# A change to a kernel

A Trainium2 kernel in raw Bass. Each change is traced through the code before it is run; then its result is given, and at the end why.

## The inputs

From the reference program:

~~~python
kernel_name = 'mk_prb_d1_jaxref_r4_d80e76'
~~~

The reference program's inputs, by name, type and shape:

~~~text
L0_attn_x: float32 [8, 1024, 256]
L0_attn_Wq: float32 [256, 512]
L0_attn_Wk: float32 [256, 512]
L0_attn_Wv: float32 [256, 256]
L0_attn_Wo: float32 [256, 256]
L0_attn_lambda_q1: float32 [16]
L0_attn_lambda_k1: float32 [16]
L0_attn_lambda_q2: float32 [16]
L0_attn_lambda_k2: float32 [16]
L0_attn_gamma: float32 [256]
L0_attn_beta: float32 [256]
L0_ffn_q_node_w: float32 [15, 256]
L0_ffn_q_node_b: float32 [15]
L0_ffn_q_w1: float32 [16, 256, 64]
L0_ffn_q_b1: float32 [16, 64]
L0_ffn_q_w2: float32 [16, 64, 256]
L0_ffn_q_b2: float32 [16, 256]
L0_ffn_k_node_w: float32 [15, 256]
L0_ffn_k_node_b: float32 [15]
L0_ffn_k_w1: float32 [16, 256, 64]
L0_ffn_k_b1: float32 [16, 64]
L0_ffn_k_w2: float32 [16, 64, 256]
L0_ffn_k_b2: float32 [16, 256]
L0_ffn_v_node_w: float32 [15, 256]
L0_ffn_v_node_b: float32 [15]
L0_ffn_v_w1: float32 [16, 256, 64]
L0_ffn_v_b1: float32 [16, 64]
L0_ffn_v_w2: float32 [16, 64, 256]
L0_ffn_v_b2: float32 [16, 256]
~~~

## The kernel

This version passes the check below. Parts that the changes do not touch are left out, as marked.

~~~python
import math
from contextlib import ExitStack
import numpy as np
import concourse.bass as bass
from concourse import mybir
F32 = mybir.dt.float32
BF16 = mybir.dt.bfloat16
ALU = mybir.AluOpType
ACT = mybir.ActivationFunctionType
AX = mybir.AxisListType
P = 128
BATCH, SEQ, DIM = 8, 1024, 256
KC = DIM // P
TT = SEQ // P
CH = 512
NCH = SEQ // CH
NFFF, LEAVES, NODES, LEAF_W, DEPTH = 3, 16, 15, 64, 4
HID = LEAVES * LEAF_W
HT = HID // P
BIG = 2.0 ** 100
HEADS, HD = 16, 16
PARTS = 4
SETS = BATCH * HEADS // 2
# ... lines 24 to 26 left out
KS = TERMS * HD
KM = KS + 3 * PARTS
RING = 4
STEPS = NCH * TT
SCALE = HD ** -0.5
LN_EPS = 1e-5
# ... lines 33 to 35 left out
    def __init__(self, base):
        self.base, self.at = base, 0
    def take(self, *shape, dt=F32):
        n = int(np.prod(shape))
        words = (n * (2 if dt == BF16 else 4) + 3) // 4
        words = (words + 7) // 8 * 8
        view = self.base[:, self.at:self.at + words]
        self.at += words
        if dt == BF16:
            view = view.bitcast(BF16)
        view = view[:, 0:n]
        if len(shape) > 1:
            names = "abcde"[:len(shape)]
            sizes = {k: v for k, v in zip(names, shape)}
            view = view.rearrange(f"p ({' '.join(names)}) -> p {' '.join(names)}", **sizes)
        return view
class Chain:
    def __init__(self, eng, sem, start=0):
        self.eng, self.sem, self.n = eng, sem, start
    def __call__(self, ins):
        ins.then_inc(self.sem, 1)
        self.n = self.n + 1
        self.eng.wait_ge(self.sem, self.n)
def rstd_newton(nc, link, out, var, guess, tmp):
    link(nc.vector.reciprocal(out, guess))
    link(nc.vector.tensor_tensor(tmp, out, out, ALU.mult))
    link(nc.vector.tensor_tensor(tmp, tmp, var, ALU.mult))
    link(nc.vector.tensor_scalar(tmp, tmp, -0.5, 1.5, ALU.mult, ALU.add))
    link(nc.vector.tensor_tensor(out, out, tmp, ALU.mult))
def ffn_stage(nc, ctx, base, ps, x, w, scratch):
    ar = Arena(base)
# ... lines 67 to 69 left out
    w1 = ar.take(NFFF, KC, HID)
    w2 = ar.take(NFFF, HT, DIM)
# ... lines 72 to 77 left out
    ident = ar.take(P)
# ... lines 79 to 81 left out
    qk = ar.take(2, KC, SEQ)
    v = ar.take(TT, DIM)
    prob = ar.take(2, SEQ)
    probT = ar.take(2, TT, P)
    ffn_out = ar.take(TT, DIM)
# ... lines 87 to 93 stand in the diff
    var_ready, guess_ready, xn_ready = sem("var_ready"), sem("guess_ready"), sem("xn_ready")
# ... lines 95 to 100 stand in the diff
    LINKS = 5 + 1 + 3 * TT
    assert A_PER % 4 == 0 and V_PER % 4 == 0
    units = [(f, c) for f in range(NFFF) for c in range(NCH)]
# ... lines 104 to 112 left out
    v_att = v_first + len(units) * (HT // 2 + 2)
    def bank_a(k):
        return ps[:, (k % 4) * CH:(k % 4) * CH + CH]
# ... lines 116 to 123 stand in the diff
            nc.sync.dma_start(xs, x[0].rearrange("(t p) d -> p t d", p=P)).then_inc(x_in, 16)
            for dst, name in ((nodeT, "nodeT"), (nodeb[0:NFFF * NODES], "nodeb"), (off_leaf, "off_leaf"),
# ... lines 126 to 133 stand in the diff
                sp.wait_ge(ring_a_used, b * A_PER + 2 + 4)
                sp.wait_ge(ring_v_used, b * V_PER + 2 + 4)
                nc.sync.dma_start(scratch["xnT"][b], xnT).then_inc(xnT_out, 16)
                sp.wait_ge(ffn_stored, b * 16)
                nc.sync.dma_start(ffn_out, x[b].rearrange("(t p) d -> p t d", p=P)).then_inc(sum_in, 16)
                sp.wait_ge(ring_v_used, b * V_PER + V_PER + 4)
                nc.sync.dma_start(scratch["ffn"][b].rearrange("(t p) d -> p t d", p=P), ffn_out).then_inc(ffn_stored, 16)
            sp.wait_ge(x_in, 16 * (BATCH + 1))
            sp.wait_ge(xnT_out, 16 * BATCH)
# ... lines 143 to 149 stand in the diff
                    return bank_a(k)
                def take_v(k):
                    pe.wait_ge(ring_v_used, b * V_PER + k + 1)
                    return bank_v(k)
# ... lines 154 to 163 left out
                for c in range(NCH):
                    bank = take_v(v_bits + c)
                    for k in range(KC):
                        last = nc.tensor.matmul(bank[0:NFFF * NODES, :], nodeT[:, k, :],
                                                xnT[:, k, c * CH:(c + 1) * CH], start=k == 0, stop=k == KC - 1)
                    last.then_inc(ring_v_full, 1)
                for c in range(NCH):
                    pe.wait_ge(ring_v_used, b * V_PER + v_bits + c + 1 + 4)
                    nc.tensor.matmul(take_a(a_sel + c), off_count, bits[:, c * CH:(c + 1) * CH],
# ... lines 173 to 178 stand in the diff
                        bank = (take_v if odd else take_a)(k)
                        cols = slice(c * CH, (c + 1) * CH)
                        nc.tensor.matmul(bank, off_leaf[:, f, t, :], bits[:, cols], start=True, stop=False)
                        for kc in range(KC):
                            last = nc.tensor.matmul(bank, w1[:, f, kc, t * P:(t + 1) * P], xnT[:, kc, cols],
                                                    start=False, stop=kc == KC - 1)
                        last.then_inc(ring_v_full if odd else ring_a_full, 1)
# ... lines 186 to 220 left out
                def turn(t):
                    pe.wait_ge(ring_a_used, b * A_PER + a_att + 2 * t + 2 + 4)
                    for h in range(2):
                        bank = take_v(v_prob(t) + h)
                        for q in range(4):
                            kt = 4 * h + q
                            last = nc.tensor.transpose(bank[:, q * P:(q + 1) * P],
                                                       prob[:, t % 2, kt * P:(kt + 1) * P], ident)
# ... lines 229 to 235 stand in the diff
                    last.then_inc(ring_v_full, 1)
                scores(0)
                for t in range(TT):
# ... lines 239 to 250 stand in the diff
                    return bank_a(k)
                act.wait_ge(xnT_out, b * 16)
                for k in range(KC):
                    nc.scalar.activation(xnT[:, k, CH:SEQ], full(k), ACT.Copy).then_inc(ring_a_used, 1)
                for c in range(NCH):
                    nc.scalar.activation(sel[:, c * CH:(c + 1) * CH], full(a_sel + c), ACT.Relu,
                                         scale=-1.0, bias=1.0).then_inc(ring_a_used, 1)
                for u, (f, c) in enumerate(units):
                    for t in range(0, HT, 2):
                        nc.scalar.activation(hid[:, u % 2, t, :], full(a_hid + u * (HT // 2) + t // 2), ACT.Relu,
                                             bias=b1[:, f * HT + t:f * HT + t + 1]).then_inc(ring_a_used, 1)
                act.wait_ge(var_ready, b + 2)
                nc.scalar.activation(guess, var, ACT.Sqrt).then_inc(guess_ready, 1)
                for t in range(TT):
# ... lines 265 to 274 stand in the diff
            def norm_stats(link, bb):
                dve.wait_ge(x_in, bb * 16 + 16)
                for t in range(TT):
                    ins = nc.vector.bn_stats(stats[:, t, :], xs[:, t, :])
                link(ins)
                nc.vector.memset(tmp, 0.0)
                for t in range(TT):
                    ins = nc.vector.bn_aggr(mv[:, t, :], stats[:, t, :])
                link(ins)
                nc.vector.tensor_scalar(var, mv[:, :, 1], LN_EPS, None, ALU.add).then_inc(var_ready, 1)
            def norm_apply(link, bb):
                dve.wait_ge(guess_ready, bb + 1)
                rstd_newton(nc, link, rstd, var, guess, tmp)
                for t in range(TT):
                    ins = nc.vector.tensor_scalar(xn[:, t, :], xs[:, t, :], mv[:, t, 0:1], rstd[:, t:t + 1],
                                                  ALU.subtract, ALU.mult)
                ins.then_inc(xn_ready, 1)
            link0(nc.vector.memset(bits, 1.0))
            nc.vector.memset(rowsum, 0.0).then_inc(ring_a_used, 4)
            nc.vector.memset(rowmax, 0.0).then_inc(ring_v_used, 4)
# ... lines 295 to 301 stand in the diff
                def full(k):
                    dve.wait_ge(ring_v_full, b * V_PER + k + 1)
                    return bank_v(k)
                dve.wait_ge(xnT_out, b * 16)
                for k in range(KC):
                    nc.vector.tensor_copy(xnT[:, k, 0:CH], full(k)).then_inc(ring_v_used, 1)
# ... lines 308 to 333 left out
                def row_max(t):
                    dve.wait_ge(ring_a_full, b * A_PER + a_att + 2 * t + 2)
                    bk = (a_att + 2 * t) % 4 * CH
# ... lines 337 to 342 stand in the diff
                    if t + 1 < TT:
                        row_max(t + 1)
# ... lines 345 to 356 stand in the diff
    rest = ar.take(2, SEQ)
    xnT = ar.take(KC, SEQ)
    wqk = ar.take(KC, 2, P)
# ... lines 360 to 363 left out
    ident = ar.take(P)
# ... lines 365 to 367 left out
    oset = ar.take(TT, P)
# ... lines 369 to 373 left out
    zeros = ar.take(SEQ, dt=BF16)
    lam_in = ar.take(4, HD)
# ... lines 376 to 383 stand in the diff
    slot_in = [sem(f"slot{s}_in") for s in range(RING)]
    oset_stored = sem("oset_stored")
    lam_dots, lam_exps = sem("lam_dots"), sem("lam_exps")
    aux_full, aux_used = sem("aux_full"), sem("aux_used")
    score_full, exp_done = sem("score_full"), sem("exp_done")
    value_done, value_copied, oturned = sem("value_done"), sem("value_copied"), sem("oturned")
    split_ready, oset_ready = sem("split_ready"), sem("oset_ready")
    mparts_ready, shift_ready = sem("mparts_ready"), sem("shift_ready")
    zeros_ready = sem("zeros_ready")
    dchain, pchain = sem("dchain"), sem("pchain")
    score = ps[:, 0:4 * CH].rearrange("p (a b) -> p a b", a=PARTS)
    value_bank = ps[:, 4 * CH:5 * CH]
    AUX = 3
    aux_bank = [ps[:, (5 + n) * CH:(6 + n) * CH] for n in range(AUX)]
# ... lines 398 to 404 stand in the diff
            out += [("v", n) for n in range(len(V_TILES))]
        if step in (1, 2, 3, 4) and s % 2 == 1 and not tail:
            out.append(("qk", step - 1))
        if step == 2 and not (tail and s == 3):
            out.append(("shift", 0))
        if step == 4 and s > 0:
# ... lines 411 to 416 stand in the diff
            out.append(("o", 2))
        return out
    def uses_before(s, step, kind, number, tail=False):
        count = 0
        for s2 in range(RING):
            for step2 in range(STEPS):
                for one in extras(s2, step2, tail):
                    count += 1
                    if (s2, step2, one) == (s, step, (kind, number)):
                        return count
        return count
    MAXIMA = PARTS * TT * NCH
    PROLOGUE = [("qk", 0, n) for n in range(4)] + [("v", 0, n) for n in range(len(V_TILES))] + [("qk", 1, n) for n in range(4)] + \
        [("max", 0, n) for n in range(MAXIMA)] + [("shift", 0, 0)] + [("max", 1, n) for n in range(MAXIMA)]
    PRO = len(PROLOGUE)
    PER_ITER = uses_before(RING, 0, "", 0)
    LAST_V = len(V_TILES) - 1
    assert PER_ITER % AUX == 0
    with nc.Block() as block:
        @block.sync
        def _(sp):
            nc.sync.dma_start(ident, w["ident"]).then_inc(consts_in, 16)
# ... lines 439 to 444 stand in the diff
                nc.sync.dma_start(xnT, scratch["xnT"][t // 4]).then_inc(tile_in, 16)
                nc.sync.dma_start(wqk, w["wqk"][t % 4]).then_inc(tile_in, 16)
                nc.sync.dma_start(wv, w["wv"][t % 4]).then_inc(tile_in, 16)
            def store_split(t):
                sp.wait_ge(split_ready, t * 4 + 4)
# ... lines 450 to 453 left out
            def load_set(t, half, slot):
                for a, parts in enumerate((TERM_Q, TERM_K)):
                    for i, part in enumerate(parts):
                        src = scratch["split"][t, a, part, 64 * half:64 * half + 64, :]
                        nc.sync.dma_start(ring[HD * i:HD * (i + 1), slot, a],
                                          src.rearrange("(j d) t -> d j t", d=HD)).then_inc(slot_in[slot], 16)
# ... lines 460 to 462 left out
            load_set(0, 1, 1)
            sp.wait_ge(aux_used, PROLOGUE.index(("v", 0, LAST_V)) + 1 + AUX)
# ... lines 465 to 471 stand in the diff
                        if not (tail and s == 2):
                            load_set(i * 2 + (s // 2 + 1), 1, (s + 3) % RING)
                        if not tail:
                            sp.wait_ge(aux_used, i * PER_ITER + (PRO + AUX + uses_before(s, 1, "v", LAST_V)))
                            load_tile(i * 2 + (s // 2 + 2))
# ... lines 477 to 488 stand in the diff
                pe.wait_ge(aux_used, k + 1)
            def project_qk(t, number, bank):
                a, c = number // 2, number % 2
                pe.wait_ge(tile_in, t * 48 + 48)
                for kc in range(KC):
                    last = nc.tensor.matmul(aux_bank[bank], wqk[:, kc, a, :], xnT[:, kc, c * CH:(c + 1) * CH],
# ... lines 495 to 532 left out
            def values(i, s, step):
                c, kt = step // TT, step % TT
                pe.wait_ge(exp_done, i * SCORES + (2 * (STEPS * s + step) + 2 + 2))
                if kt == 0:
                    pe.wait_ge(value_copied, i * (2 * RING) + (2 * s + c + 2))
                for j in range(PARTS):
                    last = nc.tensor.matmul(value_bank[32 * j:32 * j + 32, :],
# ... lines 540 to 546 stand in the diff
                    project_qk(n, number, k % AUX)
                elif kind == "v":
                    project_v(number, k % AUX)
# ... lines 550 to 555 left out
            def body(i, tail):
                k = 0
                for s in range(RING):
                    for step in range(STEPS):
# ... lines 560 to 562 left out
                        for n, (kind, number) in enumerate(todo + [("", 0)]):
# ... lines 564 to 577 left out
                            if kind == "v":
                                project_v(number, bank)
                            elif kind == "qk":
# ... lines 581 to 586 stand in the diff
                                if number == 0:
                                    pe.wait_ge(slot_in[(s + 2) % RING], i * 192 + 192 * (1 + (s + 2) // RING))
                                row_scores(number, (s + 2) % RING, bank)
# ... lines 590 to 593 left out
        def _(act):
# ... lines 595 to 600 left out
            def body(i):
                for s in range(RING):
                    for step in range(STEPS):
                        g = STEPS * s + step
                        act.wait_ge(value_done, i * (STEPS * RING) + (g + 1))
                        for h in range(2):
                            act.wait_ge(score_full, i * SCORES + (2 * g + h + 1))
                            nc.scalar.activation(prob[:, step % 2, 2 * h:2 * h + 2, :], score[:, 2 * h:2 * h + 2, :],
                                                 ACT.Exp, scale=SCALE).then_inc(exp_done, 1)
                        if step == TT:
# ... lines 611 to 616 stand in the diff
        @block.gpsimd
        def _(pool):
            def split_rest(t, used):
                for number in range(4):
                    a, c = number // 2, number % 2
                    cols = slice(c * CH, (c + 1) * CH)
                    pool.wait_ge(aux_used, used(number))
                    nc.gpsimd.tensor_tensor(split[:, a, 1, cols], rest[:, a, cols], zeros[:, 0:CH], ALU.add
                                            ).then_inc(pchain, 1)
# ... lines 626 to 633 stand in the diff
                last.then_inc(shift_ready, 1)
            pool.wait_ge(zeros_ready, 1)
# ... lines 636 to 638 left out
            def body(i, tail):
                def used(s, step, kind, number):
                    return i * PER_ITER + (PRO + AUX + uses_before(s, step, kind, number, tail))
# ... lines 642 to 651 stand in the diff
        @block.vector
        def _(dve):
            link = Chain(dve, dchain)
            nc.vector.memset(lam[:, 0:1], 0.0).then_inc(aux_used, AUX)
            nc.vector.memset(sign[:, :, 0], 1.0).then_inc(exp_done, 2)
            nc.vector.memset(sign[:, :, 2], 1.0).then_inc(value_done, 2)
# ... lines 658 to 663 stand in the diff
            dve.wait_ge(lam_loaded, 64)
            for n in range(2):
                link(nc.vector.tensor_tensor(lam_prod, lam_in[:, 2 * n], lam_in[:, 2 * n + 1], ALU.mult))
                ins = nc.vector.tensor_reduce(lam_dot[:, n:n + 1], lam_prod, AX.X, ALU.add)
# ... lines 668 to 675 left out
            def full(k):
                dve.wait_ge(aux_full, k + 1)
# ... lines 678 to 701 left out
            def read_shift(n, bank):
                dve.wait_ge(shift_ready, n)
                nc.vector.tensor_copy(mrow[KS:KM, :], aux_bf16[bank][KS:KM, :]).then_inc(aux_used, 1)
            def read_o(link, i, s, c, k, bank):
                src = aux_bank[bank].rearrange("p (q j d) -> p q j d", q=4, j=PARTS)
                link(nc.vector.reciprocal(linv, src[:, :, :, HD]))
                link(nc.vector.tensor_tensor(linv, linv, sign, ALU.mult))
                nc.vector.tensor_tensor(omul, src[:, :, :, 0:HD], linv.unsqueeze(3).to_broadcast([P, 4, PARTS, HD]),
# ... lines 710 to 716 stand in the diff
            for k, (kind, n, number) in enumerate(PROLOGUE):
                full(k)
                if kind == "qk":
# ... lines 720 to 722 left out
                elif kind == "shift":
                    read_shift(n, k % AUX)
                else:
# ... lines 726 to 735 stand in the diff
                link = Chain(dve, dchain, i * per_iter + links_before)
                k = 0
                for s in range(RING):
                    for step in range(STEPS):
                        for kind, number in extras(s, step, tail):
                            at = i * PER_ITER + (PRO + k)
# ... lines 742 to 745 left out
                                read_v(number, (s // 2 + 1) % 2, bank)
                            elif kind == "qk":
# ... lines 748 to 754 stand in the diff
                                if number == MAXIMA - 1:
                                    split_max(link, at + 1 + AUX)
# ... lines 757 to 880 stand in the diff
        side = leaf >> depth & 1
        path.append((cur, side))
# ... lines 883 to 895 left out
def build(nc, args):
    with ExitStack() as ctx:
        scratch = {
# ... lines 899 to 911 stand in the diff
    att = {k[len("L0_attn_"):]: v for k, v in a.items() if k.startswith("L0_attn_")}
    ffn = [{k[len("L0_ffn_q_"):]: v for k, v in a.items() if k.startswith(f"L0_ffn_{f}_")} for f in "qkv"]
    def chunks(m):
        return m.reshape(-1, P, m.shape[1]).transpose(1, 0, 2)
# ... lines 916 to 923 left out
    return {
# ... lines 925 to 928 left out
        "lq1": att["lambda_q1"], "lk1": att["lambda_k1"], "lq2": att["lambda_q2"], "lk2": att["lambda_k2"],
        "gamma": att["gamma"], "beta": att["beta"],
# ... lines 931 to 937 stand in the diff
        "off_count": count.astype(bf16),
# ... lines 939 to 946 left out
    arrays, args = {}, {}
    for name, value in laid_out(inputs).items():
        value = np.ascontiguousarray(value)
        arrays[f"in_{name}"] = value
        args[name] = nc.dram_tensor(f"in_{name}", value.shape, mybir.dt.from_np(value.dtype),
                                    kind="ExternalInput").ap()
# ... lines 953 to 956 left out
~~~

## The check

Each version is built for the chip and then run in the instruction-level simulator with its race detector on. The run must end, and the outputs must be finite and agree with the reference within bounds. A version can fail by a data race, a semaphore race, a deadlock, NaN or inf, wrong values, a read of memory that it has not written, or a refusal by the build. The simulator fills memory that was never written with NaN and refuses most reads of bytes that still belong to an earlier tile. The race detector takes semaphore waits and drains, with what follows from them, as order. Queue order serves between TensorE's matmuls and transposes, except in the row-tile case below; on another engine it does not order a compute instruction's write after an earlier compute instruction's read, whatever the distance. It also counts as data races, when nothing orders them, two engines on one PSUM bank and 32-partition quadrant, reads included; two matmuls from different row tiles of one tiling mode into one bank and quadrant; and two Pool instructions in which different Q7 cores both read or both write the same 16 partitions, the cores being counted from each operand's start partition. A wait on an engine's compute instruction covers its earlier compute instructions. Most reads of SBUF or PSUM bytes last written under another tensor's name are refused, padding included.

## Change 1, to the kernel above

~~~diff
--- before.py
+++ after.py
@@ -87,7 +87,7 @@
     stats = ar.take(TT, 6)
     mv = ar.take(TT, 2)
     var, guess, rstd, tmp = ar.take(TT), ar.take(TT), ar.take(TT), ar.take(TT)
-    rowmax, nbias, rowsum, rinv = ar.take(2, 1), ar.take(2, 1), ar.take(2, 1), ar.take(2, 1)
+    rowmax, nbias, rowsum, rinv = ar.take(2, 1), ar.take(2, 1), ar.take(TT, 1), ar.take(2, 1)
     def sem(name):
         return ctx.enter_context(nc.semaphore("f_" + name))
     weights_in, x_in, xnT_out, ffn_stored = sem("weights_in"), sem("x_in"), sem("xnT_out"), sem("ffn_stored")
@@ -95,6 +95,7 @@
     ring_a_full, ring_a_used = sem("ring_a_full"), sem("ring_a_used")
     ring_v_full, ring_v_used = sem("ring_v_full"), sem("ring_v_used")
     sum_in = sem("sum_in")
+    w_in = [sem(f"w{f}_in") for f in range(NFFF)]
     nbias_ready, dchain = sem("nbias_ready"), sem("dchain")
     A_PER = 2 + 2 + NFFF * NCH * HT // 2 + 2 * TT
     V_PER = 2 + 2 + NFFF * NCH * (HT // 2 + 2) + 3 * TT
@@ -116,8 +117,10 @@
     def bank_v(k):
         return ps[:, (4 + k % 4) * CH:(4 + k % 4) * CH + CH]
     def v_prob(t):
-        return v_att + 3 * t
-    N_W = 10
+        return v_att + 2 * t + max(t - 1, 0)
+    def v_value(t):
+        return v_prob(t + 1) + 2 if t < TT - 1 else v_value(t - 1) + 1
+    N_SMALL = 7
     with nc.Block() as block:
         @block.sync
         def _(sp):
@@ -126,8 +129,8 @@
                               (off_count, "off_count"), (ident, "ident"), (b1, "b1"), (b2, "b2")):
                 nc.sync.dma_start(dst, w[name]).then_inc(weights_in, 16)
             for f in range(NFFF):
-                nc.sync.dma_start(w1[:, f], w["w1"][f]).then_inc(weights_in, 16)
-            nc.sync.dma_start(w2, w["w2"]).then_inc(weights_in, 16)
+                nc.sync.dma_start(w1[:, f], w["w1"][f]).then_inc(w_in[f], 16)
+                nc.sync.dma_start(w2[:, f], w["w2"][f]).then_inc(w_in[f], 16)
             with sp.Fori(0, BATCH) as b:
                 sp.wait_ge(xn_ready, b + 1)
                 nc.sync.dma_start(xs, x[(b + 1) % BATCH].rearrange("(t p) d -> p t d", p=P)).then_inc(x_in, 16)
@@ -143,7 +146,7 @@
             sp.wait_ge(ffn_stored, 16 * BATCH)
         @block.tensor
         def _(pe):
-            pe.wait_ge(weights_in, 16 * (N_W + 1))
+            pe.wait_ge(weights_in, 16 * N_SMALL)
             with pe.Fori(0, BATCH) as b:
                 def take_a(k):
                     pe.wait_ge(ring_a_used, b * A_PER + k + 1)
@@ -173,6 +176,7 @@
                                      start=True, stop=True).then_inc(ring_a_full, 1)
                 def hidden(u):
                     f, c = units[u]
+                    pe.wait_ge(w_in[f], 32)
                     for t in range(HT):
                         odd = t % 2
                         k = t // 2 + (v_hid(u) if odd else a_hid + u * (HT // 2))
@@ -229,7 +233,7 @@
                         last.then_inc(ring_v_full, 1)
                 def values(t):
                     pe.wait_ge(ring_v_used, b * V_PER + v_prob(t) + 2 + 4)
-                    bank = take_v(v_prob(t) + 2)
+                    bank = take_v(v_value(t))
                     for kt in range(TT):
                         last = nc.tensor.matmul(bank[:, 0:DIM], probT[:, t % 2, kt, :], v[:, kt, :],
                                                 start=kt == 0, stop=kt == TT - 1)
@@ -239,12 +243,14 @@
                     if t + 1 < TT:
                         scores(t + 1)
                     turn(t)
-                    values(t)
+                    if t > 0:
+                        values(t - 1)
+                values(TT - 1)
         @block.scalar
         def _(act):
             act.wait_ge(var_ready, 1)
             nc.scalar.activation(guess, var, ACT.Sqrt).then_inc(guess_ready, 1)
-            act.wait_ge(weights_in, 16 * (N_W + 1))
+            act.wait_ge(weights_in, 16 * N_SMALL)
             with act.Fori(0, BATCH) as b:
                 def full(k):
                     act.wait_ge(ring_a_full, b * A_PER + k + 1)
@@ -265,10 +271,10 @@
                     full(a_att + 2 * t + 1)
                     act.wait_ge(nbias_ready, b * TT + t + 1)
                     if t >= 2:
-                        act.wait_ge(ring_v_used, b * V_PER + v_prob(t - 2) + 3 + 4)
+                        act.wait_ge(ring_v_used, b * V_PER + v_prob(t - 2) + 2 + 4)
                     bk = (a_att + 2 * t) % 4 * CH
                     nc.scalar.activation(prob[:, t % 2, :], ps[:, bk:bk + SEQ], ACT.Exp, scale=FFN_SCALE,
-                                         bias=nbias[:, t % 2], accum_out=rowsum[:, t % 2]).then_inc(ring_a_used, 2)
+                                         bias=nbias[:, t % 2], accum_out=rowsum[:, t]).then_inc(ring_a_used, 2)
         @block.vector
         def _(dve):
             link0 = Chain(dve, dchain)
@@ -295,7 +301,7 @@
             norm_stats(link0, 0)
             norm_apply(link0, 0)
             n0 = link0.n
-            dve.wait_ge(weights_in, 16 * (N_W + 1))
+            dve.wait_ge(weights_in, 16 * N_SMALL)
             per_batch = 2 + 5 + TT * 2
             with dve.Fori(0, BATCH) as b:
                 link = Chain(dve, dchain, b * per_batch + n0)
@@ -337,6 +343,10 @@
                     link(nc.vector.tensor_reduce(rowmax[:, t % 2], ps[:, bk:bk + SEQ], AX.X, ALU.max))
                     nc.vector.tensor_scalar(nbias[:, t % 2], rowmax[:, t % 2], -FFN_SCALE, None, ALU.mult
                                             ).then_inc(nbias_ready, 1)
+                def value(t):
+                    link(nc.vector.reciprocal(rinv[:, t % 2], rowsum[:, t]))
+                    nc.vector.scalar_tensor_tensor(ffn_out[:, t, :], full(v_value(t))[:, 0:DIM], rinv[:, t % 2],
+                                                   ffn_out[:, t, :], ALU.mult, ALU.add).then_inc(ring_v_used, 1)
                 row_max(0)
                 dve.wait_ge(sum_in, b * 16 + 16)
                 for t in range(TT):
@@ -345,12 +355,12 @@
                     for h in range(2):
                         nc.vector.tensor_copy(probT[:, t % 2, 4 * h:4 * h + 4, :].rearrange("p a b -> p (a b)"),
                                               full(v_prob(t) + h)).then_inc(ring_v_used, 1)
-                    link(nc.vector.reciprocal(rinv[:, t % 2], rowsum[:, t % 2]))
-                    nc.vector.scalar_tensor_tensor(ffn_out[:, t, :], full(v_prob(t) + 2)[:, 0:DIM], rinv[:, t % 2],
-                                                   ffn_out[:, t, :], ALU.mult, ALU.add).then_inc(ring_v_used, 1)
+                    if t > 0:
+                        value(t - 1)
                     if t == 3:
                         norm_apply(link, b + 1)
-def attention_stage(nc, ctx, base, ps, w, scratch):
+                value(TT - 1)
+def attention_stage(nc, ctx, base, ps, w, scratch, out):
     ar = Arena(base)
     ring = ar.take(RING, 2, PARTS, SEQ, dt=BF16)
     split = ar.take(2, 3, SEQ, dt=BF16)
@@ -376,8 +386,11 @@
     lam_prod = ar.take(HD)
     lam_dot, lam_exp, lam = ar.take(2), ar.take(2), ar.take(1)
     sign = ar.take(4, PARTS)
+    proj = OutputGroup(nc, ctx, ar, "a_")
     def sem(name):
         return ctx.enter_context(nc.semaphore("a_" + name))
+    o_zeroed, o_zero_stored, group_in, group_out = (
+        sem("o_zeroed"), sem("o_zero_stored"), sem("group_in"), sem("group_out"))
     consts_in, lam_loaded = sem("consts_in"), sem("lam_loaded")
     tile_in = sem("tile_in")
     split_stored = sem("split_stored")
@@ -398,7 +411,7 @@
     aux_bf16 = [a.bitcast(BF16) for a in aux_bank]
     ITERS = SETS // RING
     SCORES = 2 * STEPS * RING
-    V_TILES = ((0, 3), (3, 6), (6, 8))
+    V_TILES = ((0, TT),)
     def extras(s, step, tail):
         out = []
         if step == 1 and s % 2 == 0 and not (tail and s == 2):
@@ -411,6 +424,8 @@
             out.append(("o", 1))
         if step == 11:
             out.append(("o", 0))
+        if s == 2 and step in (5, 6, 8, 9):
+            out.append(("turn" if step < 8 else "out", step % 5 if step < 8 else step - 8))
         if not (tail and s >= 2):
             out += [("max", 4 * step + n) for n in range(4)]
         if s == RING - 1 and step == STEPS - 1:
@@ -439,6 +454,7 @@
             nc.sync.dma_start(identb, w["identb"]).then_inc(consts_in, 16)
             for s in range(RING):
                 nc.sync.dma_start(ring[KS:KM, s, 1], w["pick"]).then_inc(consts_in, 16)
+            proj.load_consts(nc.sync, w, consts_in)
             for n, name in enumerate(("lq1", "lk1", "lq2", "lk2")):
                 nc.sync.dma_start(lam_in[:, n], w[name].partition_broadcast(P)).then_inc(lam_loaded, 16)
             def load_tile(t):
@@ -465,7 +481,16 @@
             load_tile(1)
             store_split(1)
             load_set(1, 0, 2)
+            sp.wait_ge(o_zeroed, 1)
+            for n in range(4):
+                nc.sync.dma_start(scratch["o"][n].rearrange("t p d -> p t d"), oset[:, 0:4]
+                                  ).then_inc(o_zero_stored, 16)
+            sp.wait_ge(o_zero_stored, 64)
             def body(i, tail):
+                group = (i + (2 * BATCH - 2)) % (2 * BATCH)
+                o_at = i // 2 * 4 + i % 2 + 4
+                if not tail:
+                    group, o_at = sp.snap(group), sp.snap(o_at)
                 for s in range(RING):
                     sp.wait_ge(score_full, i * SCORES + 2 * STEPS * s)
                     if s % 2 == 0:
@@ -477,12 +502,20 @@
                     elif not tail:
                         store_split(i * 2 + (s // 2 + 2))
                         load_set(i * 2 + (s // 2 + 2), 0, (s + 3) % RING)
+                    if s == 1:
+                        sp.wait_ge(oset_stored, i * 32)
+                        proj.load(nc.sync, scratch, i, group, group_in)
+                sp.wait_ge(proj.y_ready, i + 1)
+                proj.store(nc.sync, out, group, group_out)
                 sp.wait_ge(oset_ready, i * (2 * RING) + (2 * RING + 2))
-                nc.sync.dma_start(scratch["o"][i].rearrange("t p d -> p t d"), oset).then_inc(oset_stored, 16)
+                for h in range(2):
+                    nc.sync.dma_start(scratch["o"][o_at + 2 * h].rearrange("t p d -> p t d"), oset[:, 4 * h:4 * h + 4]
+                                      ).then_inc(oset_stored, 16)
             with sp.Fori(0, ITERS - 1) as i:
                 body(i, False)
             body(ITERS - 1, True)
-            sp.wait_ge(oset_stored, 16 * ITERS)
+            sp.wait_ge(oset_stored, 32 * ITERS)
+            sp.wait_ge(group_out, 16 * ITERS)
         @block.tensor
         def _(pe):
             def aux(k):
@@ -540,7 +573,7 @@
                                             vaug[:, s // 2, kt, 2 * (s % 2) + j // 2, :], prob[:, step % 2, j, :],
                                             start=kt == 0, stop=kt == TT - 1, tile_position=(0, 32 * j))
                 last.then_inc(value_done, 1)
-            pe.wait_ge(consts_in, 16 * (2 + RING))
+            pe.wait_ge(consts_in, 16 * (2 + RING + 3))
             for k, (kind, n, number) in enumerate(PROLOGUE):
                 aux(k)
                 if kind == "qk":
@@ -581,6 +614,14 @@
                                 project_qk(i * 2 + (s // 2 + 2), number, bank)
                             elif kind == "shift":
                                 turn_shift(i * RING + (s + 1), bank)
+                            elif kind == "turn":
+                                if number == 0:
+                                    pe.wait_ge(group_in, i * 48 + 48)
+                                proj.turn(nc, aux_bank[bank], number, ident).then_inc(aux_full, 1)
+                            elif kind == "out":
+                                turned = uses_before(s, 5 + number, "turn", number, tail)
+                                pe.wait_ge(aux_used, i * PER_ITER + (PRO + AUX + turned))
+                                proj.project(nc, aux_bank[bank], number).then_inc(aux_full, 1)
                             elif kind == "o":
                                 turn_o(0 if number == 0 else 1, i * RING + (s - 1 if number == 1 else s), bank)
                             else:
@@ -611,6 +652,9 @@
                             copy_values(i, s, 0)
                         if step == 0 and s > 0:
                             copy_values(i, s - 1, 1)
+                        if s == 2 and step == STEPS - 3:
+                            act.wait_ge(proj.var_ready, i + 1)
+                            proj.guess_std(nc)
                 copy_values(i, RING - 1, 1)
             with act.Fori(0, ITERS) as i:
                 body(i)
@@ -626,8 +670,10 @@
                     pool.wait_ge(pchain, t * 4 + (number + 1))
                     nc.gpsimd.tensor_tensor(split[:, a, 2, cols], rest[:, a, cols], split[:, a, 1, cols],
                                             ALU.subtract).then_inc(split_ready, 1)
-            def place_shift(slot, used, splits):
+            def place_shift(slot, used, splits, groups=None):
                 pool.wait_ge(split_ready, splits)
+                if groups is not None:
+                    pool.wait_ge(proj.y_ready, groups)
                 pool.wait_ge(aux_used, used)
                 for j in range(PARTS):
                     last = nc.gpsimd.tensor_tensor(ring[KS:KM, slot, 0, j, :], mrow[KS:KM, :], zeros[KS:KM, :], ALU.add)
@@ -642,10 +688,12 @@
                 for s in range(RING):
                     if not (tail and s == RING - 1):
                         place_shift((s + 1) % RING, used(s, 2, "shift", 0),
-                                    ITERS * 8 if tail else i * 8 + (8 + s // 2 * 4))
+                                    ITERS * 8 if tail else i * 8 + (8 + s // 2 * 4), i * 1)
                     if s % 2 == 1 and not tail:
                         pool.wait_ge(shift_ready, i * RING + (s + 2))
                         split_rest(i * 2 + (s // 2 + 2), lambda number: used(s, 1 + number, "qk", number))
+                pool.wait_ge(group_in, i * 48 + 48)
+                proj.finish_pool(nc, pool, i)
             with pool.Fori(0, ITERS - 1) as i:
                 body(i, False)
             body(ITERS - 1, True)
@@ -658,6 +706,7 @@
             nc.vector.memset(linv, 0.0).then_inc(value_copied, 2)
             nc.vector.memset(omul, 0.0).then_inc(oset_ready, 2)
             nc.vector.memset(zeros, 0.0).then_inc(zeros_ready, 1)
+            nc.vector.memset(oset, 0.0).then_inc(o_zeroed, 1)
             link(nc.vector.memset(vaug, 0.0))
             nc.vector.memset(vaug[:, 0, :, :, HD:HD + 1], 1.0)
             link(nc.vector.memset(vaug[:, 1, :, :, HD:HD + 1], 1.0))
@@ -710,7 +759,7 @@
                                         ALU.mult).then_inc(aux_used, 1)
                 dve.wait_ge(aux_used, k + 1 + AUX)
                 if s == 0 and c == 0:
-                    dve.wait_ge(oset_stored, i * 16)
+                    dve.wait_ge(oset_stored, i * 32)
                 maps = omul.rearrange("p q (h m) d -> p q h m d", m=2)
                 dst = oset[:, 4 * c:4 * c + 4, 32 * s:32 * s + 32].rearrange("p q (h d) -> p q h d", h=2)
                 nc.vector.tensor_tensor(dst, maps[:, :, :, 0], maps[:, :, :, 1], ALU.add).then_inc(oset_ready, 1)
@@ -726,10 +775,11 @@
                     read_max(link, number, k % AUX)
                     if number == MAXIMA - 1:
                         split_max(link, k + 1 + AUX)
+            dve.wait_ge(o_zero_stored, 64)
             links_before = link.n
             def links_in(tail):
                 kinds = [e for s in range(RING) for step in range(STEPS) for e in extras(s, step, tail)]
-                return sum({"qk": 1, "o": 2}.get(kind, 0) for kind, _ in kinds) + \
+                return sum({"qk": 1, "o": 2}.get(kind, 0) for kind, _ in kinds) + OutputGroup.LINKS + \
                     4 * sum(e == ("max", MAXIMA - 1) for e in kinds)
             per_iter = links_in(False)
             def body(i, tail):
@@ -748,7 +798,18 @@
                                 read_qk(link, i * 2 + (s // 2 + 2), number, bank)
                             elif kind == "shift":
                                 read_shift(i * RING + (s + 1), bank)
+                            elif kind == "turn":
+                                proj.read_turned(nc, aux_bank[bank], number).then_inc(aux_used, 1)
+                            elif kind == "out":
+                                if number == 0:
+                                    dve.wait_ge(group_out, i * 16)
+                                proj.read_projected(nc, aux_bank[bank], number).then_inc(aux_used, 1)
+                                if number == 1:
+                                    dve.wait_ge(aux_used, at + 1 + AUX)
+                                    proj.stats(nc, link)
                             elif kind == "o":
+                                if (s, step) == (3, 11):
+                                    proj.normalise(nc, dve, link, i)
                                 read_o(link, i, s - 1 if number == 1 else s, 0 if number == 0 else 1, at, bank)
                             else:
                                 read_max(link, number, bank)
@@ -757,124 +818,142 @@
             with dve.Fori(0, ITERS - 1) as i:
                 body(i, False)
             body(ITERS - 1, True)
-def output_stage(nc, ctx, base, ps, w, scratch, out):
+class OutputGroup:
+    G = 4
+    LINKS = 2 + 5
+    def __init__(self, nc, ctx, ar, prefix):
+        G = self.G
+        self.o_in = ar.take(2, G, P)
+        self.sum_in = ar.take(G, DIM)
+        self.oT = ar.take(G, KC, P)
+        self.y = ar.take(G, DIM)
+        self.wo = ar.take(KC, DIM)
+        self.gamma = ar.take(DIM)
+        self.beta = ar.take(DIM)
+        self.bn = ar.take(G, 6)
+        self.mv = ar.take(G, 2)
+        self.var, self.guess, self.rstd, self.tmp = ar.take(G), ar.take(G), ar.take(G), ar.take(G)
+        def sem(name):
+            return ctx.enter_context(nc.semaphore(prefix + name))
+        self.var_ready, self.guess_ready = sem("var_ready"), sem("guess_ready")
+        self.normal_ready, self.pchain, self.y_ready = sem("normal_ready"), sem("group_pchain"), sem("y_ready")
+    def load_consts(self, sp, w, done):
+        sp.dma_start(self.wo, w["wo"]).then_inc(done, 16)
+        sp.dma_start(self.gamma, w["gamma"].partition_broadcast(P)).then_inc(done, 16)
+        sp.dma_start(self.beta, w["beta"].partition_broadcast(P)).then_inc(done, 16)
+    def tokens(self, a, g):
+        return a.rearrange("b (h t p) d -> (b h) p t d", p=P, t=self.G)[g]
+    def load(self, sp, scratch, at, g, done):
+        for half in range(2):
+            src = scratch["o"].rearrange("(g a) t p d -> g a p t d", a=2)[at][half]
+            sp.dma_start(self.o_in[:, half], src).then_inc(done, 16)
+        sp.dma_start(self.sum_in, self.tokens(scratch["ffn"], g)).then_inc(done, 16)
+    def store(self, sp, out, g, done):
+        sp.dma_start(self.tokens(out, g), self.y).then_inc(done, 16)
+    def turn(self, nc, bank, n, ident):
+        for q in range(2):
+            for kc in range(KC):
+                at = (q * KC + kc) * P
+                last = nc.tensor.transpose(bank[:, at:at + P], self.o_in[:, kc, 2 * n + q], ident)
+        return last
+    def project(self, nc, bank, n):
+        for q in range(2):
+            for kc in range(KC):
+                last = nc.tensor.matmul(bank[:, q * DIM:(q + 1) * DIM], self.oT[:, 2 * n + q, kc], self.wo[:, kc],
+                                        start=kc == 0, stop=kc == KC - 1)
+        return last
+    def read_turned(self, nc, bank, n):
+        return nc.vector.tensor_copy(self.oT[:, 2 * n:2 * n + 2].rearrange("p a b c -> p (a b c)"), bank)
+    def read_projected(self, nc, bank, n):
+        return nc.vector.tensor_copy(self.y[:, 2 * n:2 * n + 2].rearrange("p a b -> p (a b)"), bank)
+    def stats(self, nc, link):
+        for q in range(self.G):
+            ins = nc.vector.bn_stats(self.bn[:, q], self.y[:, q])
+        link(ins)
+        nc.vector.memset(self.tmp, 0.0)
+        for q in range(self.G):
+            ins = nc.vector.bn_aggr(self.mv[:, q], self.bn[:, q])
+        link(ins)
+        nc.vector.tensor_scalar(self.var, self.mv[:, :, 1], LN_EPS, None, ALU.add).then_inc(self.var_ready, 1)
+    def normalise(self, nc, dve, link, n):
+        dve.wait_ge(self.guess_ready, n + 1)
+        rstd_newton(nc, link, self.rstd, self.var, self.guess, self.tmp)
+        for q in range(self.G):
+            ins = nc.vector.tensor_scalar(self.y[:, q], self.y[:, q], self.mv[:, q, 0:1], self.rstd[:, q:q + 1],
+                                          ALU.subtract, ALU.mult)
+        ins.then_inc(self.normal_ready, 1)
+    def guess_std(self, nc):
+        nc.scalar.activation(self.guess, self.var, ACT.Sqrt).then_inc(self.guess_ready, 1)
+    def finish_pool(self, nc, pool, n):
+        pool.wait_ge(self.normal_ready, n + 1)
+        wide = [P, self.G, DIM]
+        nc.gpsimd.tensor_tensor(self.y, self.y, self.gamma.unsqueeze(1).to_broadcast(wide), ALU.mult
+                                ).then_inc(self.pchain, 1)
+        pool.wait_ge(self.pchain, n * 2 + 1)
+        nc.gpsimd.tensor_tensor(self.y, self.y, self.beta.unsqueeze(1).to_broadcast(wide), ALU.add
+                                ).then_inc(self.pchain, 1)
+        pool.wait_ge(self.pchain, n * 2 + 2)
+        nc.gpsimd.tensor_tensor(self.y, self.y, self.sum_in, ALU.add).then_inc(self.y_ready, 1)
+def last_groups_stage(nc, ctx, base, ps, w, scratch, out):
     ar = Arena(base)
-    G = 4
-    o_in = ar.take(2, 2, G, P)
-    f_in = ar.take(2, G, DIM)
-    oT = ar.take(2, G, KC, P)
-    y = ar.take(2, G, DIM)
-    wo = ar.take(KC, DIM)
-    gamma = ar.take(DIM)
-    beta = ar.take(DIM)
     ident = ar.take(P)
-    stats = ar.take(G, 6)
-    mv = ar.take(G, 2)
-    var, guess, rstd, tmp = ar.take(G), ar.take(G), ar.take(G), ar.take(G)
+    groups = [OutputGroup(nc, ctx, ar, f"o{h}_") for h in range(2)]
     def sem(name):
         return ctx.enter_context(nc.semaphore("o_" + name))
-    consts_in = sem("consts_in")
+    consts_in, stored, dchain = sem("consts_in"), sem("stored"), sem("dchain")
     group_in = [sem(f"group{h}_in") for h in range(2)]
-    stored = [sem(f"stored{h}") for h in range(2)]
-    turned, turned_copied, projected = sem("turned"), sem("turned_copied"), sem("projected")
-    var_ready, guess_ready, rest_ready, y_ready = sem("var_ready"), sem("guess_ready"), sem("rest_ready"), sem("y_ready")
-    dchain = sem("dchain")
-    def turn_bank(h, n):
+    turned, turned_read, projected, projected_read = (
+        sem("turned"), sem("turned_read"), sem("projected"), sem("projected_read"))
+    def bank(h, n):
         return ps[:, (4 * h + n) * CH:(4 * h + n + 1) * CH]
-    def out_tile(h, q):
-        at = (4 * h + 2) * CH + q * DIM
-        return ps[:, at:at + DIM]
-    def tokens(a, b, h):
-        return a[b, h * G * P:(h + 1) * G * P, :].rearrange("(t p) d -> p t d", p=P)
     with nc.Block() as block:
         @block.sync
         def _(sp):
-            nc.sync.dma_start(wo, w["wo"]).then_inc(consts_in, 16)
             nc.sync.dma_start(ident, w["ident"]).then_inc(consts_in, 16)
-            nc.sync.dma_start(gamma, w["gamma"].partition_broadcast(P)).then_inc(consts_in, 16)
-            nc.sync.dma_start(beta, w["beta"].partition_broadcast(P)).then_inc(consts_in, 16)
-            def load(b, h):
-                for half in range(2):
-                    src = scratch["o"][b * 2 + half, G * h:G * h + G]
-                    nc.sync.dma_start(o_in[:, h, half], src.rearrange("t p d -> p t d")).then_inc(group_in[h], 16)
-                nc.sync.dma_start(f_in[:, h], tokens(scratch["ffn"], b, h)).then_inc(group_in[h], 16)
-            load(0, 0)
-            load(0, 1)
-            with sp.Fori(0, BATCH) as b:
-                for h in range(2):
-                    sp.wait_ge(y_ready, b * 2 + (h + 1))
-                    nc.sync.dma_start(tokens(out, b, h), y[:, h]).then_inc(stored[h], 16)
-                    load((b + 1) % BATCH, h)
-            for h in range(2):
-                sp.wait_ge(stored[h], 16 * BATCH)
-                sp.wait_ge(group_in[h], 48 * (BATCH + 1))
+            for h, g in enumerate(groups):
+                g.load(nc.sync, scratch, 2 * BATCH + h, 2 * BATCH - 2 + h, group_in[h])
+                g.load_consts(nc.sync, w, consts_in)
+            for h, g in enumerate(groups):
+                sp.wait_ge(g.y_ready, 1)
+                g.store(nc.sync, out, 2 * BATCH - 2 + h, stored)
+            sp.wait_ge(stored, 32)
         @block.tensor
         def _(pe):
-            pe.wait_ge(consts_in, 64)
-            with pe.Fori(0, BATCH) as b:
-                for h in range(2):
-                    pe.wait_ge(group_in[h], b * 48 + 48)
-                    for n in range(2):
-                        for q2 in range(2):
-                            for kc in range(KC):
-                                at = (q2 * KC + kc) * P
-                                last = nc.tensor.transpose(turn_bank(h, n)[:, at:at + P],
-                                                           o_in[:, h, kc, 2 * n + q2], ident)
-                        last.then_inc(turned, 1)
-                    pe.wait_ge(y_ready, b * 2 + h)
-                    for q in range(G):
-                        if q % 2 == 0:
-                            pe.wait_ge(turned_copied, b * 4 + (2 * h + q // 2 + 1))
-                        for kc in range(KC):
-                            last = nc.tensor.matmul(out_tile(h, q), oT[:, h, q, kc], wo[:, kc], start=kc == 0,
-                                                    stop=kc == KC - 1)
-                        if q % 2 == 1:
-                            last.then_inc(projected, 1)
+            pe.wait_ge(consts_in, 16 * 7)
+            for h, g in enumerate(groups):
+                pe.wait_ge(group_in[h], 48)
+                for n in range(2):
+                    g.turn(nc, bank(h, n), n, ident).then_inc(turned, 1)
+            for h, g in enumerate(groups):
+                for n in range(2):
+                    pe.wait_ge(turned_read, 2 * h + n + 1)
+                    g.project(nc, bank(h, 2 + n), n).then_inc(projected, 1)
         @block.scalar
         def _(act):
-            with act.Fori(0, BATCH) as b:
-                for h in range(2):
-                    for n in range(2):
-                        act.wait_ge(turned, b * 4 + (2 * h + n + 1))
-                        nc.scalar.activation(oT[:, h, 2 * n:2 * n + 2], turn_bank(h, n), ACT.Copy
-                                             ).then_inc(turned_copied, 1)
-                    act.wait_ge(var_ready, b * 2 + (h + 1))
-                    nc.scalar.activation(guess, var, ACT.Sqrt).then_inc(guess_ready, 1)
+            for h, g in enumerate(groups):
+                act.wait_ge(g.var_ready, 1)
+                g.guess_std(nc)
         @block.gpsimd
         def _(pool):
-            pool.wait_ge(consts_in, 64)
-            with pool.Fori(0, BATCH) as b:
-                for h in range(2):
-                    pool.wait_ge(group_in[h], b * 48 + 48)
-                    nc.gpsimd.tensor_tensor(f_in[:, h], f_in[:, h], beta.unsqueeze(1).to_broadcast([P, G, DIM]),
-                                            ALU.add).then_inc(rest_ready, 1)
+            pool.wait_ge(consts_in, 16 * 7)
+            for h, g in enumerate(groups):
+                pool.wait_ge(group_in[h], 48)
+                g.finish_pool(nc, pool, 0)
         @block.vector
         def _(dve):
-            dve.wait_ge(consts_in, 64)
-            per_batch = 2 * (2 + 5 + 2)
-            with dve.Fori(0, BATCH) as b:
-                link = Chain(dve, dchain, b * per_batch)
-                for h in range(2):
-                    for q in range(G):
-                        dve.wait_ge(projected, b * 4 + (2 * h + q // 2 + 1))
-                        ins = nc.vector.bn_stats(stats[:, q], out_tile(h, q))
-                    link(ins)
-                    nc.vector.memset(tmp, 0.0)
-                    for q in range(G):
-                        ins = nc.vector.bn_aggr(mv[:, q], stats[:, q])
-                    link(ins)
-                    nc.vector.tensor_scalar(var, mv[:, :, 1], LN_EPS, None, ALU.add).then_inc(var_ready, 1)
-                    dve.wait_ge(guess_ready, b * 2 + (h + 1))
-                    rstd_newton(nc, link, rstd, var, guess, tmp)
-                    dve.wait_ge(stored[h], b * 16)
-                    for q in range(G):
-                        ins = nc.vector.tensor_scalar(y[:, h, q], out_tile(h, q), mv[:, q, 0:1], rstd[:, q:q + 1],
-                                                      ALU.subtract, ALU.mult)
-                    link(ins)
-                    link(nc.vector.tensor_tensor(y[:, h], y[:, h], gamma.unsqueeze(1).to_broadcast([P, G, DIM]),
-                                                 ALU.mult))
-                    dve.wait_ge(rest_ready, b * 2 + (h + 1))
-                    nc.vector.tensor_tensor(y[:, h], y[:, h], f_in[:, h], ALU.add).then_inc(y_ready, 1)
+            link = Chain(dve, dchain)
+            for h, g in enumerate(groups):
+                for n in range(2):
+                    dve.wait_ge(turned, 2 * h + n + 1)
+                    g.read_turned(nc, bank(h, n), n).then_inc(turned_read, 1)
+            for h, g in enumerate(groups):
+                for n in range(2):
+                    dve.wait_ge(projected, 2 * h + n + 1)
+                    g.read_projected(nc, bank(h, 2 + n), n).then_inc(projected_read, 1)
+                dve.wait_ge(projected_read, 2 * h + 2)
+                g.stats(nc, link)
+            for g in groups:
+                g.normalise(nc, dve, link, 0)
 def leaf_path(leaf):
     cur, path = 0, []
     for depth in range(DEPTH - 1, -1, -1):
@@ -899,13 +978,13 @@
             "xnT": nc.dram_tensor("scratch_xnT", [BATCH, P, KC, SEQ], F32, kind="Internal").ap(),
             "ffn": nc.dram_tensor("scratch_ffn", [BATCH, SEQ, DIM], F32, kind="Internal").ap(),
             "split": nc.dram_tensor("scratch_split", [SETS // 2, 2, 3, P, SEQ], BF16, kind="Internal").ap(),
-            "o": nc.dram_tensor("scratch_o", [SETS // RING, TT, P, P], F32, kind="Internal").ap(),
+            "o": nc.dram_tensor("scratch_o", [4 * (BATCH + 1), TT // 2, P, P], F32, kind="Internal").ap(),
         }
         base = ctx.enter_context(nc.sbuf_tensor("arena", [P, 52800], F32))
         ps = ctx.enter_context(nc.psum_tensor("psum", [P, 8 * CH], F32))
         ffn_stage(nc, ctx, base, ps, args["x"], args, scratch)
-        attention_stage(nc, ctx, base, ps, args, scratch)
-        output_stage(nc, ctx, base, ps, args, scratch, args["out"])
+        attention_stage(nc, ctx, base, ps, args, scratch, args["out"])
+        last_groups_stage(nc, ctx, base, ps, args, scratch, args["out"])
 def laid_out(inputs):
     bf16 = mybir.dt.np(BF16)
     a = {k: np.asarray(v) for k, v in inputs.items()}
@@ -931,7 +1010,7 @@
         "nodeT": chunks(np.concatenate([p["node_w"].T for p in ffn], 1)),
         "nodeb": np.concatenate([p["node_b"] for p in ffn])[:, None],
         "w1": np.stack([chunks(p["w1"].transpose(1, 0, 2).reshape(DIM, HID)) for p in ffn]),
-        "w2": np.stack([chunks(p["w2"].reshape(HID, DIM)) for p in ffn], 1),
+        "w2": np.stack([chunks(p["w2"].reshape(HID, DIM)) for p in ffn]),
         "b1": np.concatenate([p["b1"].reshape(HT, P).T for p in ffn], 1),
         "b2": b2,
         "off_leaf": unit.astype(bf16),
~~~

### Trace

1. Hunks in order.
- FFN: `rowsum` goes from 2 to TT slots; `w_in[f]` is new; `v_prob`/`v_value` renumber the v ring; `N_W` becomes `N_SMALL = 7`; w1/w2 loads are split per f; `values(t-1)` runs after `turn(t)`; exp waits `v_prob(t-2)+2+4`; DVE gets `value(t)`.
- Attention: `OutputGroup` `proj`; semaphores `o_zeroed`, `o_zero_stored`, `group_in`, `group_out`; `V_TILES` is one tile; "turn"/"out" extras at s=2; `scratch["o"]` is [36,4,P,P]; sync, PE, ACT, Pool and DVE each get a share.
- `last_groups_stage` replaces `output_stage`; the w2 layout puts f first.

2. Weights. The small list is nodeT, nodeb, off_leaf, off_count, ident, b1, b2, which is 7, and the old 10+1 was 7+3+1. `hidden(u)` waits `w_in[f]` at 32, the full sum of the w1 and w2 loads of that f. `w["w2"][f]` is [P,HT,DIM] and matches `w2[:, f]`. The w2 matmul lines are left out; a use of w2 on the results of `hidden(u)` follows that wait on PE.

3. V ring numbers relative to `v_att`. turn0: 0,1. turn1: 2,3; value0: 4. turn2: 5,6; value1: 7. Turn7: 20,21; value6: 22; value7: 23. That is 24 = 3*TT, so `V_PER` holds. PE order is turn(t), values(t-1); DVE order is copies(t), value(t-1); both count alike.

4. Can copies(t) overwrite `probT[:, t%2]` while values(t-2) reads it? DVE ran value(t-2) in trip t-1, and it waited `full(v_value(t-2))`. Closed. values(t) waits `v_prob(t) + 2 + 4`, both copies. Exp(t) overwrites `prob[:, t%2]` after the copies of t-2, which follow the transposes that read it.

5. `rowsum[:, t]`: DVE's reciprocal precedes its `full(v_value(t))`. Is exp(t) ordered? The copies of t waited on turn(t), which waited `ring_a_used` for exp(t). In the next batch exp(t) waits `nbias_ready`, raised by DVE after value(7). `rinv` slot reuse at t+2 follows the linked reciprocal of t+1, whose wait covers the read at t. Links per batch remain 2+5+2*TT. Space: 2 words and 8 words both round to 8.

6. FFN cycle? exp(2) needs copies(0), issued by DVE before row_max(2); turn(0) needs exp(0) only; values(0) follows turn(1), which needs exp(1). No instruction waits on a later trip.

7. Aux counts. V per iteration falls from 2*3 to 2*1, and 2 turn + 2 out are added: net 0, so `PER_ITER % AUX == 0` still holds. PRO falls by 2 to 138. Does one v tile fit a bank? A tile carries 4 heads of 16 columns, 64 per token tile (four tiles make DIM 256); 8*64 = 512 fp32, exactly one bank. The body of `project_v` is left out. Both it and `read_v` are driven by the tile number.

8. DRAM slots. `o_at = i//2*4 + i%2 + 4`, plus 2h: i=0 writes 4 and 6; i=1 writes 5 and 7; i=15 writes 33 and 35. With `(g a)`, slot g=2(b+1)+h holds channel halves a=0,1. `load(at=i)` is group i-2: i=2 reads 4 and 5, stored by iterations 0 and 1; the sync wait `oset_stored, i * 32` covers both. i=0,1 read slots 0..3, zero-filled and awaited through `o_zero_stored` 64; their output goes to groups 14 and 15, zero variance plus eps, finite. The last stage rewrites those from slots 16 and 17, after `group_out, 16 * ITERS`.

9. Zero fill. The memset of `oset` raises `o_zeroed`; sync stores; DVE waits `o_zero_stored, 64` before any read_o. Sync reaches this after store_split(1), which depends only on the prologue, so no cycle.

10. Group buffers. `o_in`/`sum_in` are reloaded at s=1 of i+1, after sync passed `y_ready, i + 1`. That increment comes from Pool's add that reads sum_in, downstream of DVE's normalise and PE's turns. `y` is overwritten by read_projected after `group_out, i * 16`. `oT` is overwritten after DVE has seen the earlier project through aux_full. PE's project waits `aux_used` at PRO+AUX+turned, which includes its turn.

11. Stats. `stats` has 2 links and rstd_newton 5, equal to `LINKS = 2 + 5` in links_in, tail included. The bn_stats read of y follows `aux_used, at + 1 + AUX`. bn_aggr follows the linked bn_stats. Guess: ACT waits var_ready i+1 at s=2, step 13; DVE makes it at step 9. normalise at (3,11) waits guess_ready i+1. The next var write follows that wait; the next guess write follows a later var_ready. `rstd` and `mv` rewrites come after linked instructions.

12. Pool gamma and beta: Pool has no wait on consts_in in attention. Is the load ordered? normal_ready follows DVE's read of a project, after PE's `consts_in, 16 * (2 + RING + 3)`: ident, identb, 4 picks, 3 new. Closed transitively.

13. Pool cores. place_shift starts at partition KS, so its cores differ from finish_pool's on those partitions. The Trainium skill's GPSIMD page says consecutive Pool instructions are no barrier between cores. place_shift of i+1 waits `y_ready, groups` with groups = i+1, covering the previous finish_pool. The other direction: at s=3 Pool waits `shift_ready, i*RING + 5`, covering all four shifts. In the tail that wait is absent; the last shift is for slot 3 at s=2. The scores of s=3 need that slot; PE's wait is in left-out lines, but the passing kernel needs it as RAW. The "o" at (3,11) comes after those scores, and normal_ready follows it, provided DVE's left-out `full` precedes normalise; even the earlier "o" of s=3, step 4 has been read by then and comes after the first scores. Closed as far as printed.

14. Deadlock in attention. Sync ends an iteration waiting y_ready, then oset_ready; the latter was already required, and comes from the last steps. All loads for s=3 precede. PE's group_in at s=2, step 5 needs sync at s=1, which needs split_rest of s=1, made at steps 1 to 4. No backward wait.

15. Last stage. consts 1+2*3 = 7. Banks 4h+n turn, 4h+2+n project: disjoint, 8 in all. DVE reads turned before projected; PE likewise. `projected_read, 2h+2` guards stats. Each group has its own pchain at 0. Pool waits consts. SBUF is two groups of 5184 words plus ident; attention grows by 5184 words, its printed large buffers leaving ample room in 52800.

16. Legality. In `OutputGroup`, Pool touches only SBUF; PSUM reads are DVE copies with one PSUM operand; matmul outputs are 256 columns; transposes are fp32 at 128 columns. `(b h)` merges contiguous strides.

17. Weighing: no printed line leads to a fault. The riskiest new access is Pool's finish_pool beside place_shift on shifted cores, closed by `pool.wait_ge(proj.y_ready, groups)` and the shift_ready wait. The forecast is a pass, with residual doubt in the left-out project_v and PE body.

Verdict before the run: it passes the check (chance of passing: 82 in 100).

### Result

The version passed the check.

## Why change 1 passed

A near version failed with a data race:

~~~text
RaceCondition: Single-core race (core 0)
WRITE(arena) without proper synchronization with prior op READ(arena) that updates a_o_zero_stored to 32, but this WRITE only waited on a_o_zero_stored >= 0. The prior op is SDMA packets on HWDGE queue of SP (qSPDynamicHW) engines 0,1,2,3,4,5,6,7,8,9,10,11,12,13,14,15 (#106 on engine 0).
Prior Instruction I-1740 :  SP DMACopy out=[dt.float32@scratch_o_set+131072:[[128, 128], [16384, 8], [1, 128]]] in=[dt.float32@arena_set+31824:[[52800, 128], [128, 8], [1, 128]]] queue=qSPDynamicHW mode=Copy oob_is_err=True cce_op=AluOpType.bypass single_packet=False ant_dge_precooked=True  update:S[a_o_zero_stored]+=16
[cut]
~~~

From that version to this one (the hunks that bear on the fault; 5 others are left out):

~~~diff
--- before.py
+++ after.py
@@ -483,8 +483,13 @@
             load_set(1, 0, 2)
             sp.wait_ge(o_zeroed, 1)
-            for n in range(2):
-                nc.sync.dma_start(scratch["o"][n].rearrange("t p d -> p t d"), oset).then_inc(o_zero_stored, 16)
-            sp.wait_ge(o_zero_stored, 32)
+            for n in range(4):
+                nc.sync.dma_start(scratch["o"][n].rearrange("t p d -> p t d"), oset[:, 0:4]
+                                  ).then_inc(o_zero_stored, 16)
+            sp.wait_ge(o_zero_stored, 64)
             def body(i, tail):
+                group = (i + (2 * BATCH - 2)) % (2 * BATCH)
+                o_at = i // 2 * 4 + i % 2 + 4
+                if not tail:
+                    group, o_at = sp.snap(group), sp.snap(o_at)
                 for s in range(RING):
                     sp.wait_ge(score_full, i * SCORES + 2 * STEPS * s)
@@ -754,5 +760,5 @@
                 dve.wait_ge(aux_used, k + 1 + AUX)
                 if s == 0 and c == 0:
-                    dve.wait_ge(oset_stored, i * 16)
+                    dve.wait_ge(oset_stored, i * 32)
                 maps = omul.rearrange("p q (h m) d -> p q h m d", m=2)
                 dst = oset[:, 4 * c:4 * c + 4, 32 * s:32 * s + 32].rearrange("p q (h d) -> p q h d", h=2)
@@ -770,4 +776,5 @@
                     if number == MAXIMA - 1:
                         split_max(link, k + 1 + AUX)
+            dve.wait_ge(o_zero_stored, 64)
             links_before = link.n
             def links_in(tail):
~~~

The place that could most easily break is `oset`. Sync's DMAs read it to zero `scratch["o"]`, and DVE's `read_o` later writes it. In iteration 0 `dve.wait_ge(oset_stored, i * 32)` asks for 0 and holds nothing back. Sync's own `sp.wait_ge(o_zero_stored, 64)` orders sync, not DVE. `dve.wait_ge(o_zero_stored, 64)`, placed before DVE's loop, closes it: four stores of 16 each make 64, so every read is complete before the first `read_o`.

The near version lacked that DVE line. Its message names the second store: 131072 elements into `scratch_o` is 8 * 128 * 128, so n = 1, and its increment brings `a_o_zero_stored` to 32. The source pattern of 8 blocks of 128 is the whole of `oset`. The write "only waited on a_o_zero_stored >= 0". The writing instruction is cut off; likely it is the last `tensor_tensor` of `read_o`.

The deciding rule is in the message and in the Trainium skill's DMA page: a DMA's access is known to be finished once its full semaphore count has been awaited, here by the engine that overwrites the bytes or by something it follows.

The trace in hindsight. The forecast was right. Step 9 decided it: "DVE waits `o_zero_stored, 64` before any read_o" is the line whose absence failed the near version, though step 17 named the Pool pair as riskiest.

Step 8 is false at "from slots 16 and 17": 16 and 17 are the `at` values given to `load`; with two slots each they read slots 32 to 35.

Steps 2 (use of `w2`), 7 (`project_v`), 9 (the body of `store_split`), 13 (`full` and the score waits) and 15 (attention's space) rested partly on left-out lines. The pass settles those doubts for the build and the simulator, not for the chip.

To carry over. To carry over: when a change adds a DMA that reads a buffer another engine will overwrite, check that before its first write this engine awaits the DMA's full count or something else from which the DMA's completion follows; the issuing queue's own wait alone, or a loop wait that is 0 on the first trip, does not do it.
